# A change to a kernel

A Trainium2 kernel in raw Bass. Each change is traced through the code before it is run; then its result is given, and at the end why.

## The inputs

From the reference program:

~~~python
kernel_name = 'mk_prb_d1_jaxref_r4_4d471f'
_drawn_inputs = setup_inputs
def setup_inputs(seed: int=0):
    np.random.seed(seed)
    _w = jnp.asarray
    def _L0_attn_setup():
        import jax, jax.numpy as jnp
        import numpy as np
        B, T, D, N, R = (2, 512, 256, 16, 64)
        key = jax.random.key(seed)
        ks = jax.random.split(key, 8)
        sc = 0.02
        return {'x': jax.random.normal(ks[0], (B, T, D), jnp.float32), 'W_in': jax.random.normal(ks[1], (2 * D, D), jnp.float32) * sc, 'conv_w': jax.random.normal(ks[2], (D, 3), jnp.float32) * sc, 'W_x': jax.random.normal(ks[3], (R + 2 * N, D), jnp.float32) * sc, 'W_dt': jax.random.normal(ks[4], (D, R), jnp.float32) * sc, 'b_dt': jnp.ones((D,), jnp.float32), 'A_log': jnp.full((D, N), -2.0, jnp.float32), 'D_param': jnp.ones((D,), jnp.float32), 'W_C': jax.random.normal(ks[5], (D, N), jnp.float32) * sc, 'W_out': jax.random.normal(ks[6], (D, D), jnp.float32) * sc}
    _L0_attn_in = _L0_attn_setup()
    def _L0_ffn_setup():
        import jax, jax.numpy as jnp
        import numpy as np
        B, C, D = (2, 512, 256)
        I = 512
        E, K = (8, 2)
        CF = 1.25
        key = jax.random.key(seed)
        k1, k2, k3, k4 = jax.random.split(key, 4)
        scale = 0.02
        return {'hidden_states': jax.random.normal(k1, (B, C, D), jnp.float32), 'Wg': jax.random.normal(k2, (E, D), jnp.float32) * scale, 'W1': jax.random.normal(k3, (E, D, 2 * I), jnp.float32) * scale, 'W2': jax.random.normal(k4, (E, I, D), jnp.float32) * scale}
    _L0_ffn_in = _L0_ffn_setup()
    _d = {'L0_attn_x': _L0_attn_in['x'], 'L0_attn_W_in': _L0_attn_in['W_in'], 'L0_attn_conv_w': _L0_attn_in['conv_w'], 'L0_attn_W_x': _L0_attn_in['W_x'], 'L0_attn_W_dt': _L0_attn_in['W_dt'], 'L0_attn_b_dt': _L0_attn_in['b_dt'], 'L0_attn_A_log': _L0_attn_in['A_log'], 'L0_attn_D_param': _L0_attn_in['D_param'], 'L0_attn_W_C': _L0_attn_in['W_C'], 'L0_attn_W_out': _L0_attn_in['W_out'], 'L0_ffn_Wg': _L0_ffn_in['Wg'], 'L0_ffn_W1': _L0_ffn_in['W1'], 'L0_ffn_W2': _L0_ffn_in['W2']}
    _x0 = _d['L0_attn_x']
    _d['L0_attn_x'] = jax.random.normal(jax.random.fold_in(jax.random.key(seed), 1), (1, 4096, 256), dtype=_x0.dtype)
    del _x0
    return _d
def setup_inputs(seed=0):
    import zlib
    import numpy as np
    out = dict(_drawn_inputs(seed))
    spreads = {'L0_attn_b_dt': (1.0, 0.6), 'L0_attn_A_log': (-2.0, 0.6), 'L0_attn_D_param': (1.0, 0.6)}
    factors = {'L0_attn_W_in': 8.0,
     'L0_attn_conv_w': 8.0,
     'L0_attn_W_x': 8.0,
     'L0_attn_W_C': 8.0,
     'L0_attn_W_out': 8.0,
     'L0_ffn_Wg': 29.056,
     'L0_ffn_W1': 25.376,
     'L0_ffn_W2': 25.32}
    for name, (base, spread) in spreads.items():
        noise = np.random.default_rng([zlib.crc32(name.encode()), seed]).standard_normal(out[name].shape)
        drawn = base * np.exp(spread * noise) if base else spread * noise
        out[name] = jnp.asarray(drawn.astype(out[name].dtype))
    for name, factor in factors.items():
        out[name] = (out[name] * factor).astype(out[name].dtype)
    return out
~~~

## The kernel

This version passes the check below. Parts that the changes do not touch are left out, as marked.

~~~python
import concourse.bass as bass
from concourse import mybir
from contextlib import ExitStack
P = 128
T, D, NS, R = 4096, 256, 16, 64
NE, F, CAP = 8, 512, 1280
TC = 512
NCH, TPC, KD = T // TC, TC // P, D // P
QT = 256
NQ, NA = CAP // QT, F // P
NU = KD * NS
EPS = 1e-5
RC = R + NS
CW, CB, CA, CD, CEND = 0, 6, 8, 40, 42
OUT_OF_BOUNDS = 16384
DX = D + 2
def build(nc, x, w_in, w_out, w_x, w_dtc, wg, par, w1, w2, out):
    f32, f32r, bf16 = mybir.dt.float32, mybir.dt.float32r, mybir.dt.bfloat16
    i32, u32 = mybir.dt.int32, mybir.dt.uint32
    ALU, ACT, AX = mybir.AluOpType, mybir.ActivationFunctionType, mybir.AxisListType.X
    table_in = nc.dram_tensor("expert_in", [NE * CAP, DX], f32, kind="Internal").ap()
    table_out = nc.dram_tensor("expert_out", [2 * T, D], f32, kind="Internal").ap()
    ctx = ExitStack()
    with ctx:
        def sb(name, shape, dt=f32):
            return ctx.enter_context(nc.sbuf_tensor(name, shape, dt))
        def sem(name):
            return ctx.enter_context(nc.semaphore(name))
        ident = sb("ident", [P, P])
        identb = sb("identb", [P, P], bf16)
        before = sb("before", [P, P], bf16)
        onesb = sb("onesb", [P, P], bf16)
        select = sb("select", [3 * NS, NS, P], bf16)
        desc = sb("desc", [P, TPC, NE])
        w_in_sb = sb("w_in_sb", [P, KD, 2 * D])
        w_out_sb = sb("w_out_sb", [P, KD, D])
        w_x_sb = sb("w_x_sb", [P, KD, R + 2 * NS])
        w_dtc_sb = sb("w_dtc_sb", [RC, D])
# ... lines 39 to 49 left out
        xn = [region[:, 2048 + h * TPC * DX:2048 + (h + 1) * TPC * DX].rearrange("p (j d) -> p j d", d=DX) for h in range(2)]
        xnT = [region[:, 4112 + h * 1024:5136 + h * 1024].rearrange("p (k t) -> p k t", t=TC) for h in range(2)]
        zeros = region[:, 6160:6160 + NZ]
        decay = region[:, 0:4096].rearrange("p (u t) -> p u t", t=TC)
        state = region[:, 4096:8192].rearrange("p (g u t) -> p g u t", u=4, t=TC)
        rows = region[:, 0:4096].rearrange("p (h j k d) -> p h j k d", h=2, j=TPC, d=D)
        stats = sb("stats", [P, TPC, 6])
        mv = sb("mv", [P, TPC, 2])
        sd = sb("sd", [P, TPC])
        rstd = sb("rstd", [P, TPC])
        lg = sb("lg", [P, TPC, NE])
        lg2 = sb("lg2", [P, TPC, NE])
        eq = sb("eq", [P, TPC, NE])
        top = sb("top", [P, TPC, 2])
        code = sb("code", [P, TPC, 2])
        hot = sb("hot", [P, TPC, 2, NE])
        hotb = sb("hotb", [P, TPC, NE], bf16)
        base = sb("base", [P, NE])
        pos = sb("pos", [P, TPC, NE])
        hotpos = sb("hotpos", [P, TPC, 2, NE])
        slot = sb("slot", [P, TPC, 2])
        over = sb("over", [P, TPC, 2])
        tmp2 = sb("tmp2", [P, TPC, 2])
        sidx = [sb(f"sidx{h}", [P, TPC * 2], i32) for h in range(2)]
        xs = sb("xs", [P, KD, TC])
        proj = sb("proj", [RC, TC])
        dt = sb("dt", [P, KD, TC])
        uu = sb("uu", [P, KD, TC])
        cc = sb("cc", [P, KD, TC])
        dx = sb("dx", [P, KD, TC])
        yy = sb("yy", [P, KD, TC])
        sp = sb("sp", [P, TC])
        bsplit = sb("bsplit", [P, TPC, 3 * NS], bf16)
        brest = sb("brest", [P, TPC, NS])
        bT = sb("bT", [3 * NS, TC], bf16)
        drive = sb("drive", [P, 4, TC])
        carry = sb("carry", [P, NU])
        hsum = sb("hsum", [P, TC])
        xres = w_in_sb[:, :, :].rearrange("p k (j d) -> p (k j) d", d=D)
        w1_raw = sb("w1_raw", [P, KD, 2 * F])
        w1_hi = sb("w1_hi", [P, KD, 2 * F], f32r)
        w1_lo = sb("w1_lo", [P, KD, 2 * F], f32r)
        w2_sb = sb("w2_sb", [P, NA, D])
        xe = [sb(f"xe{b}", [P, QT // P, DX]) for b in range(3)]
        xe_hi = sb("xe_hi", [P, KD, QT], f32r)
        xe_lo = sb("xe_lo", [P, KD, QT], f32r)
        hh = [sb(f"hh{b}", [P, NA, QT]) for b in range(3)]
        eo = [sb(f"eo{b}", [P, QT // P, D]) for b in range(3)]
        second = sb("second", [P, QT // P])
        oidx = [sb(f"oidx{q}", [P, QT // P], i32) for q in range(NQ)]
        ps = ctx.enter_context(nc.psum_tensor("ps", [P, 8, 512], f32))
        ps_t = ps[:, 0:2, :]
        ps_x = ps[:, 2:4, :]
        ps_z = ps[:, 4:6, :].rearrange("p b (j d) -> p (b j) d", d=D)
        ps_l = ps[:, 6, 0:TPC * NE].rearrange("p (j e) -> p j e", e=NE)
        ps_r = ps[:, 7, 0:TPC * NE].rearrange("p (j e) -> p j e", e=NE)
        ps_c = ps[:, 7, TPC * NE:(TPC + 1) * NE]
        ps_h = ps[:, 0:4, :].rearrange("p a (g t) -> p a g t", t=QT)
        ps_b = ps[:, 4:6, :]
        m0 = ps[:, 6, :]
# ... lines 110 to 119 left out
        S = {n: sem(n) for n in names}
# ... lines 121 to 126 left out
        def wait(eng, name, value):
            if isinstance(value, int) and value <= 0:
                return
            eng.wait_ge(S[name] if isinstance(name, str) else name, value)
        def buffer(it, q):
            return BUF[q], it * BUF.count(BUF[q]) + BUF[:q].count(BUF[q])
        def settle(eng):
            eng.sem_inc(S["settled"], 1)
        def x_rows(c, n=TPC):
            return x[bass.ds(c * TC, n * P), :].rearrange("(j p) d -> p j d", p=P)
        block = ctx.enter_context(nc.Block())
        @block.sync
        def _(sp_):
            e = sp_
            def load_x(c, h):
                e.dma_start(xin[h], x_rows(c)).then_inc(d_xin[h], 16)
# ... lines 143 to 154 left out
            def load_w1(i):
                e.dma_start(w1_raw[:, :, :], w1[bass.ds(i * P, P), :].rearrange("p (k f) -> p k f", k=KD)).then_inc(S["d_raw"], 16)
            def load_w2(i):
                e.dma_start(w2_sb[:, :, :], w2[bass.ds(i * P, P), :].rearrange("p (a d) -> p a d", a=NA)).then_inc(S["d_w2"], 16)
            def load_xe(i, q):
                src = table_in[bass.ds(i * CAP + q * QT, QT), :].rearrange("(j p) d -> p j d", p=P)
                e.dma_start(xe[BUF[q]][:, :, :], src).then_inc(d_xe[BUF[q]], 16)
            load_w1(0)
            load_w2(0)
# ... lines 164 to 166 left out
            def next_xe(it, q):
                wait(e, "pe_t", it * NQ + (q - 1))
                wait(e, "v_oidx", it * NQ + (q - 1))
                load_xe(it + q // NQ, q % NQ)
            def step(it, first, last):
                if not first:
                    wait(e, "pe_s2", it * NQ)
                    load_w2(it)
                    wait(e, "g_x", it)
                    e.dma_start(xres, x_rows(it - 1)).then_inc(S["d_xr"], 16)
                next_xe(it, 2)
                if not last:
                    wait(e, "v_wlo", it * NA + NA)
                    load_w1(it + 1)
                for q in range(3, NQ if last else NQ + 2):
                    next_xe(it, q)
# ... lines 183 to 188 left out
            for b in range(3):
                e.wait_ge(d_send[b], 32 * NE * BUF.count(b))
            wait(e, "g_y", 2 * NCH)
            wait(e, "v_scan", NCH * NU)
            with e.Fori(0, NCH // 2) as i:
                for h in range(2):
# ... lines 195 to 200 left out
        def _(g):
            cnt = [0]
            def inc(ins):
                cnt[0] += 1
                ins.then_inc(S["const_ready"], 1)
# ... lines 206 to 246 left out
            def drive_job(J, m):
                wait(g, "v_dt", J + 1)
                wait(g, "g_y", J - 1)
                g.tensor_tensor(uu[:, m, :], dt[:, m, :], xs[:, m, :], ALU.mult).then_inc(S["g_u"], 1)
                g.tensor_scalar(dx[:, m, :], xs[:, m, :], par_sb[:, CD + m:CD + m + 1], 0.0, ALU.mult, ALU.add).then_inc(S["g_u"], 1)
# ... lines 252 to 269 left out
            def y_job(it, m):
                J = it * 2 + m
                wait(g, "g_group", it * 8 + 4 * (m + 1))
                wait(g, "a_c", J + 1)
                wait(g, "pe_op", it * 2)
                g.tensor_tensor(hsum[:, :], hsum[:, :], cc[:, m, :], ALU.mult).then_inc(S["g_y_step"], 1)
                wait(g, "g_y_step", J + 1)
                g.tensor_tensor(yy[:, m, :], hsum[:, :], dx[:, m, :], ALU.add).then_inc(S["g_y"], 1)
            def add_x(c):
                wait(g, "v_op", c * 2 + 2)
                wait(g, "d_xr", (c + 1) * 16)
                zc = z[:, bass.ds(c * TPC, TPC), :]
                g.tensor_tensor(zc, zc, xres, ALU.add).then_inc(S["g_x"], 1)
            def send(it, q):
                b, before_ = buffer(it, q)
                wait(g, "a_eo", it * NQ + (q + 1))
                wait(g, "v_oidx", it * NQ + (q + 1))
                settle(g)
                for j in range(QT // P):
                    g.indirect_dma_start(table_out, bass.IndirectOffsetOnAxis(ap=oidx[q][:, j:j + 1].bitcast(u32), axis=0),
                                         eo[b][:, j, :], None, bounds_check=2 * T - 1, oob_is_err=False).then_inc(d_send[b], 16)
            drive_job(0, 0)
            def step(it, first, last):
                group.n = 0
                drive_job(it * 2 + 1, 1)
                for G in range(8):
                    if G in (0, 1) and not first:
                        send(it - 1, 3 + G)
                    if G == 3:
                        if first:
                            wait(g, "zero_out", 16 * ZERO_OUT_DMAS)
                        send(it, 0)
                    group(it, G)
                    if G == 3:
                        y_job(it, 0)
                    if G == 4 and not first:
                        add_x(it - 1)
                    if G == 4:
                        send(it, 1)
                    if G == 5 and not last:
                        drive_job(it * 2 + 2, 0)
                    if G == 6:
                        send(it, 2)
                y_job(it, 1)
                assert group.n == G_STEPS
# ... lines 315 to 322 left out
        def _(a):
# ... lines 324 to 328 left out
            wait(a, "d_par", 16)
            a.activation(a_neg[:, :], par_sb[:, CA:CA + NU], ACT.Exp).then_inc(S["a_aneg"], 1)
            def deviation(c):
                a.wait_ge(S["var_ready"], c + 1)
                a.activation(sd[:, :], mv[:, :, 1], ACT.Sqrt).then_inc(S["sd_ready"], 1)
            def keep_xnT(c, h):
                a.wait_ge(S["t_done"], c + 1)
                a.wait_ge(S["z_done"], c + 1)
                a.activation(xnT[h], ps_t, ACT.Copy).then_inc(S["xnT_ready"], 1)
            def keep_xc(c):
                a.wait_ge(S["xc_done"], c + 1)
                a.activation(xc[:, :, bass.ds(c * TC + 1, TC)], ps_x, ACT.Copy).then_inc(S["xc_kept"], 1)
            deviation(0)
            keep_xnT(0, 0)
# ... lines 343 to 354 left out
            def split_w(i, q4, part):
                if q4 is not None:
                    wait(a, "pe_s1", q4 + part + 1)
                if part == 0:
                    wait(a, "d_raw", i * 16 + 16)
                dst = w1_hi[:, :, :].rearrange("p k (g f) -> p k g f", g=2)[:, :, :, part * P:(part + 1) * P]
                src = w1_raw[:, :, :].rearrange("p k (g f) -> p k g f", g=2)[:, :, :, part * P:(part + 1) * P]
                for k in range(KD):
                    a.activation(dst[:, k], src[:, k], ACT.Copy).then_inc(S["a_whi"], 1)
            def dt_job(J, m):
                b = par_sb[:, CB + m:CB + m + 1]
                wait(a, "pe_dt", J + 1)
                wait(a, "v_dt", J)
                wait(a, "g_u", 2 * J - 2)
                a.activation(sp[:, :], m0, ACT.Abs, bias=b).then_inc(S["a_abs"], 1)
                a.activation(dt[:, m, :], m0, ACT.Relu, bias=b).then_inc(S["a_dt_read"], 1)
                wait(a, "a_abs", J + 1)
                a.activation(sp[:, :], sp[:, :], ACT.Exp, scale=-1.0).then_inc(S["a_ex"], 1)
                wait(a, "a_ex", J + 1)
                a.activation(sp[:, :], sp[:, :], ACT.Ln, bias=1.0).then_inc(S["a_lg"], 1)
            def c_job(J, m):
                wait(a, "pe_c", J + 1)
                wait(a, "g_y", J - 1)
                a.activation(cc[:, m, :], m0, ACT.Copy).then_inc(S["a_c"], 1)
            def silu_xs(c):
                wait(a, "v_conv", c * 2 + 2)
                a.activation(xs[:, :, :], xs[:, :, :], ACT.Silu).then_inc(S["a_xs"], 1)
            def proj_out(c):
                wait(a, "pe_xd", c + 1)
                a.activation(proj[:, :], m0[0:RC, :], ACT.Copy).then_inc(S["a_proj"], 1)
            def bt_out(c):
                wait(a, "pe_bt", c + 1)
                a.activation(bT[:, :], m0b[0:3 * NS, 0:TC], ACT.Copy).then_inc(S["a_bt"], 1)
            a.wait_ge(S["idx_ready"], NCH)
            a.activation(gap[:, :], gap[:, :], ACT.Exp).then_inc(S["a_gate"], 1)
# ... lines 390 to 394 left out
            c_job(0, 0)
            bt_out(0)
            wait(a, "rows_sent", 2 + NCH)
            wait(a, "z_done", 2 + NCH)
            def high(it, q):
                wait(a, "pe_t", it * NQ + (q + 1))
                a.activation(xe_hi[:, :, :], m0.rearrange("p (k t) -> p k t", t=QT), ACT.Copy).then_inc(S["a_hi"], 1)
            def exps(it, n):
                for _ in range(min(n, NU - exps.u)):
                    u = exps.u
                    exps.u += 1
                    if u % NS == 0:
                        wait(a, "v_dt", it * 2 + (u // NS + 1))
                    wait(a, "v_scan", it * NU + (u - 7))
                    a.activation(decay[:, u % 8, :], dt[:, u // NS, :], ACT.Exp, scale=a_neg[:, u:u + 1]).then_inc(S["a_exp"], 1)
            def eo_out(it, q):
                b, uses = buffer(it, q)
                wait(a, "pe_s2", it * NQ + (q + 1))
                wait(a, d_send[b], uses * 32)
                a.activation(eo[b][:, :, :], m1.rearrange("p (j d) -> p j d", d=D), ACT.Copy).then_inc(S["a_eo"], 1)
            high(0, 0)
            def step(it, first, last):
                exps.u = 0
                exps(it, 4)
                for q in range(NQ):
                    if q >= 2:
                        eo_out(it, q - 2)
                    elif not first:
                        eo_out(it - 1, q + 3)
                    if q == 0:
                        dt_job(it * 2 + 1, 1)
                    if q == 2 and not last:
                        proj_out(it + 1)
                    exps(it, 2)
                    if q == 0:
                        c_job(it * 2 + 1, 1)
                    if q == 3 and not last:
                        dt_job(it * 2 + 2, 0)
                        c_job(it * 2 + 2, 0)
                    exps(it, 2 if q else 1)
                    if q == 1:
                        zc = z[:, bass.ds(it * TPC, TPC), :]
                        if not last:
                            silu_xs(it + 1)
                        a.activation(zc, zc, ACT.Silu).then_inc(S["a_z"], 1)
                    wait(a, "pe_s1", it * (NQ * NA) + NA * (q + 1))
                    wait(a, "pe_s2", it * NQ + (q - 1))
                    a.activation(hh[BUF[q]][:, :, :], ps_h[:, :, 0, :], ACT.Gelu).then_inc(S["a_gelu"], 1)
                    if q < NQ - 1:
                        high(it, q + 1)
                    elif not last:
                        high(it + 1, 0)
                        for part in range(NA):
                            split_w(it + 1, it * (NQ * NA) + 4 * NA, part)
                    exps(it, 3 if q < 2 else 2)
                exps(it, NU)
                if not last:
                    bt_out(it + 1)
# ... lines 453 to 467 left out
        def _(v):
            def statistics(c, h, n):
                v.wait_ge(d_xin[h], n * 16 + 16)
                for j in range(TPC):
                    v.bn_stats(stats[:, j, :], xin[h][:, j, :]).then_inc(S["v_self"], 1)
                v.wait_ge(S["v_self"], c * V0 + TPC)
                settle(v)
                for j in range(TPC):
                    v.bn_aggr(mv[:, j, :], stats[:, j, :]).then_inc(S["v_self"], 1)
                v.wait_ge(S["v_self"], c * V0 + 2 * TPC)
                v.tensor_scalar(mv[:, :, 1], mv[:, :, 1], EPS, None, ALU.add).then_inc(S["var_ready"], 1)
            def normalise(c, h):
                v.wait_ge(S["sd_ready"], c + 1)
                v.reciprocal(rstd[:, :], sd[:, :]).then_inc(S["v_self"], 1)
                v.wait_ge(S["v_self"], c * V0 + 2 * TPC + 1)
                v.wait_ge(S["rows_sent"], c + 1)
                for j in range(TPC):
                    last = v.tensor_scalar(xn[h][:, j, 0:D], xin[h][:, j, :], mv[:, j, 0:1], rstd[:, j:j + 1],
                                           ALU.subtract, ALU.mult)
                last.then_inc(S["xn_ready"], 1)
            def route(c, h):
                n = [0]
                def link(ins):
                    n[0] += 1
                    ins.then_inc(S["g_self"], 1)
                    v.wait_ge(S["g_self"], c * VR + n[0])
                def bc(ap):
                    return ap.unsqueeze(2).to_broadcast([P, TPC, NE])
                v.wait_ge(S["lg_done"], c + 1)
                link(v.tensor_copy(lg[:, :, :], ps_l))
                for k, src in enumerate((lg, lg2)):
# ... lines 499 to 503 left out
                    if k == 0:
                        link(v.scalar_tensor_tensor(lg2[:, :, :], hot[:, :, 0, :], -3.0e38, lg[:, :, :], ALU.mult, ALU.add))
                v.tensor_tensor(hotb[:, :, :], hot[:, :, 0, :], hot[:, :, 1, :], ALU.add).then_inc(S["hot_ready"], 1)
                v.tensor_tensor(gap[:, bass.ds(c * TPC, TPC)], top[:, :, 1], top[:, :, 0], ALU.subtract)
                v.tensor_copy(xn[h][:, :, D], tag[:, bass.ds(c * TPC, TPC)])
# ... lines 509 to 517 left out
                v.scalar_tensor_tensor(sidx[h][:, :].rearrange("p (j k) -> p j k", k=2), code[:, :, :], -float(CAP), tmp2[:, :, :],
                                       ALU.mult, ALU.add).then_inc(S["idx_ready"], 1)
                v.wait_ge(S["z_done"], c + 3)
                v.tensor_copy(z[:, bass.ds(c * TPC, TPC), :], ps_z).then_inc(S["z_kept"], 1)
# ... lines 522 to 535 left out
            route(NCH - 1, 1)
            def conv(c):
                wait(v, "g_u", c * 4)
                wait(v, "xc_kept", 1 + NCH)
                n = c * 4
                for tap in range(3):
                    for m in range(KD):
                        src = xc[:, m, bass.ds(c * TC + tap, TC)]
                        w = par_sb[:, CW + 3 * m + tap:CW + 3 * m + tap + 1]
                        if tap == 0:
                            v.tensor_scalar(xs[:, m, :], src, w, None, ALU.mult).then_inc(S["v_conv_step"], 1)
                        else:
                            v.wait_ge(S["v_conv_step"], n + (2 * (tap - 1) + m + 1))
                            v.scalar_tensor_tensor(xs[:, m, :], src, w, xs[:, m, :], ALU.mult, ALU.add)\
                             .then_inc(S["v_conv_step" if tap == 1 else "v_conv"], 1)
            def b_split(c):
                src = m0[:, 0:TPC * NS].rearrange("p (j n) -> p j n", n=NS)
                hi, mid, lo = (bsplit[:, :, r * NS:(r + 1) * NS] for r in range(3))
                wait(v, "pe_b", c + 1)
                v.tensor_copy(hi, src).then_inc(S["v_bs_step"], 1)
                v.wait_ge(S["v_bs_step"], c * 3 + 1)
                v.tensor_tensor(brest[:, :, :], src, hi, ALU.subtract).then_inc(S["v_bs_step"], 1)
                v.wait_ge(S["v_bs_step"], c * 3 + 2)
                v.tensor_copy(mid, brest[:, :, :]).then_inc(S["v_bs_step"], 1)
                v.wait_ge(S["v_bs_step"], c * 3 + 3)
                v.tensor_tensor(lo, brest[:, :, :], mid, ALU.subtract).then_inc(S["v_bs"], 1)
            def dt_out(J, m):
                wait(v, "a_lg", J + 1)
                v.scalar_tensor_tensor(dt[:, m, :], dt[:, m, :], 1e-5, sp[:, :], ALU.add, ALU.add).then_inc(S["v_dt"], 1)
            def split_w(i, part):
                wait(v, "a_whi", i * (2 * NA) + 2 * (part + 1))
                for k in range(KD):
                    dst, raw, hi = (t[:, :, :].rearrange("p k (g f) -> p k g f", g=2)[:, k, :, part * P:(part + 1) * P]
                                    for t in (w1_lo, w1_raw, w1_hi))
                    last = v.tensor_tensor(dst, raw, hi, ALU.subtract)
                last.then_inc(S["v_wlo"], 1)
            conv(0)
            wait(v, "a_aneg", 1)
            v.tensor_scalar(a_neg[:, :], a_neg[:, :], -1.0, None, ALU.mult).then_inc(S["v_aneg"], 1)
            wait(v, "a_gate", 1)
            v.tensor_scalar(gate[:, :, 0], gap[:, :], 1.0, None, ALU.add).then_inc(S["v_gate"], 1)
            wait(v, "v_gate", 1)
            v.reciprocal(gate[:, :, 0], gate[:, :, 0]).then_inc(S["v_gate"], 1)
            wait(v, "v_gate", 2)
            v.tensor_tensor(gate[:, :, 1], gate[:, :, 0], gap[:, :], ALU.mult).then_inc(S["v_gate"], 1)
            wait(v, "v_gate", 3)
            v.tensor_tensor(gate[:, :, :], gate[:, :, :], kept[:, :, :], ALU.mult).then_inc(S["v_gate"], 1)
            b_split(0)
            for part in range(NA):
                split_w(0, part)
            dt_out(0, 0)
            wait(v, "rows_sent", 2 + NCH)
            wait(v, "z_done", 2 + NCH)
            def low(it, q):
                b, N = BUF[q], it * NQ + (q + 1)
                wait(v, "a_hi", N)
                v.tensor_tensor(xe_lo[:, :, :], m0.rearrange("p (k t) -> p k t", t=QT), xe_hi[:, :, :],
                                ALU.subtract).then_inc(S["v_lo"], 1)
                v.tensor_scalar(second[:, :], xe[b][:, :, D + 1], desc[:, 0, bass.ds(it, 1)], float(T),
                                ALU.not_equal, ALU.mult).then_inc(S["v_tag"], 1)
                sb_, uses = buffer(it - 1, q)
                wait(v, d_send[sb_], (uses + 1) * 32)
                wait(v, "v_tag", N)
                v.scalar_tensor_tensor(oidx[q][:, :], xe[b][:, :, D], float(OUT_OF_BOUNDS), second[:, :],
                                       ALU.add, ALU.add).then_inc(S["v_oidx"], 1)
            def drive_unit(it, u):
                if u % NS == 0:
                    wait(v, "g_u", (it * 2 + (u // NS + 1)) * 2)
                wait(v, "pe_bc", it * NU + (u + 1))
                v.tensor_tensor(drive[:, u % 4, :], ps_b[:, u % 2, :], uu[:, u // NS, :], ALU.mult).then_inc(S["v_drive"], 1)
            def units(it, n):
                for _ in range(n):
                    u = units.u
                    units.u += 1
                    if u + 1 < NU:
                        drive_unit(it, u + 1)
                    if u % 4 == 0:
                        wait(v, "g_group", it * 8 + (u // 4 - 1))
                    wait(v, "a_exp", it * NU + (u + 1))
                    wait(v, "v_drive", it * NU + (u + 1))
                    v.tensor_tensor_scan(state[:, (u // 4) % 2, u % 4, :], decay[:, u % 8, :], drive[:, u % 4, :],
                                         carry[:, u:u + 1], ALU.mult, ALU.add).then_inc(S["v_scan"], 1)
            def project_out(c, half):
                wait(v, "pe_op", c * 2 + (half + 1))
                wait(v, "a_z", c + 1)
                zc = z[:, bass.ds(c * TPC + 2 * half, 2), :]
                v.tensor_tensor(zc, zc, m1.rearrange("p (j d) -> p j d", d=D), ALU.mult).then_inc(S["v_op"], 1)
            low(0, 0)
            def step(it, first, last):
                units.u = 0
                drive_unit(it, 0)
                for q in range(NQ):
                    units(it, 3 if q == 2 else 4)
                    if q == 0:
                        dt_out(it * 2 + 1, 1)
                    if q == 0 and not last:
                        conv(it + 1)
                    if q in (1, 2) and not first:
                        project_out(it - 1, q - 1)
                    if q == 2 and not last:
                        b_split(it + 1)
                    if q == 3 and not last:
                        dt_out(it * 2 + 2, 0)
                    wait(v, "a_gelu", it * NQ + (q + 1))
                    v.tensor_tensor(hh[BUF[q]][:, :, :], hh[BUF[q]][:, :, :], ps_h[:, :, 1, :], ALU.mult).then_inc(S["v_h"], 1)
                    if q < NQ - 1:
                        low(it, q + 1)
                    elif not last:
                        low(it + 1, 0)
                        for part in range(NA):
                            split_w(it + 1, part)
                    units(it, 3 if q < 3 else 2)
                assert units.u == NU
            step(0, True, False)
            with v.Fori(1, NCH - 1) as it:
                step(it, False, False)
            step(NCH - 1, False, True)
            for half in range(2):
# ... lines 654 to 656 left out
            with v.Fori(0, NCH // 2) as i:
                for h in range(2):
                    c = i * 2 + h
                    v.wait_ge(d_rows[h], i * 32 + 32)
                    for k in range(2):
                        for j in range(TPC):
                            gk = gate[:, bass.ds(c * TPC + j, 1), k]
                            zj = z[:, bass.ds(c * TPC + j, 1), :].rearrange("p j d -> p (j d)")
                            if k == 0:
                                v.scalar_tensor_tensor(rows[:, h, j, 0, :], rows[:, h, j, 0, :], gk, zj, ALU.mult, ALU.add).then_inc(S["v_sum"], 1)
                            else:
                                v.wait_ge(S["v_sum"], c * TPC + (j + 1))
# ... lines 669 to 671 left out
        def _(pe):
# ... lines 673 to 676 left out
            def transpose_x(c, h):
                pe.wait_ge(S["xn_ready"], c + 1)
                for k in range(KD):
                    for j in range(TPC):
                        last = nc.tensor.transpose(ps_t[:, k, j * P:(j + 1) * P], xn[h][:, j, k * P:(k + 1) * P], ident[:, :])
                last.then_inc(S["t_done"], 1)
# ... lines 683 to 714 left out
            chunk(NCH - 1, 1, False)
            def dt_product(J, m, prev):
                wait(pe, *prev)
                mm(m0, w_dtc_sb[0:R, m * P:(m + 1) * P], proj[0:R, :], start=True, stop=True).then_inc(S["pe_dt"], 1)
            def c_product(J, m):
                wait(pe, "a_dt_read", J + 1)
                mm(m0, w_dtc_sb[R:RC, m * P:(m + 1) * P], proj[R:RC, :], start=True, stop=True).then_inc(S["pe_c"], 1)
            def x_dbl(c, prev):
                wait(pe, *prev)
                wait(pe, "a_xs", c + 1)
                for k in range(KD):
                    last = mm(m0[0:RC, :], w_x_sb[:, k, 0:RC], xs[:, k, :], start=k == 0, stop=k == KD - 1)
                last.then_inc(S["pe_xd"], 1)
            def b_product(c):
                wait(pe, "a_proj", c + 1)
                for j in range(TPC):
                    for k in range(KD):
                        last = mm(m0[:, j * NS:(j + 1) * NS], xs[:, k, j * P:(j + 1) * P], w_x_sb[:, k, RC:RC + NS], start=k == 0, stop=k == KD - 1)
                last.then_inc(S["pe_b"], 1)
            def b_transpose(c, prev):
                wait(pe, *prev)
                wait(pe, "v_bs", c + 1)
                settle(pe)
                for j in range(TPC):
                    last = nc.tensor.transpose(m0b[0:3 * NS, j * P:(j + 1) * P], bsplit[:, j, :], identb[:, :])
                last.then_inc(S["pe_bt"], 1)
# ... lines 741 to 749 left out
            def transposes(it, q, prev):
                wait(pe, *prev)
                b, uses = buffer(it, q)
                wait(pe, d_xe[b], (uses + 1) * 16)
                for k in range(KD):
                    for j in range(QT // P):
                        last = nc.tensor.transpose(m0[:, k * QT + j * P:k * QT + (j + 1) * P], xe[b][:, j, k * P:(k + 1) * P], ident[:, :])
                last.then_inc(S["pe_t"], 1)
            def broadcast(it, n=1):
                for _ in range(n):
                    u = broadcast.u
                    if u == NU:
                        return
                    broadcast.u += 1
                    if u == 0:
                        wait(pe, "a_bt", it + 1)
                    wait(pe, "v_drive", it * NU + (u - 1))
                    mm(ps_b[:, u % 2, :], select[:, u % NS, :], bT[:, :], start=True, stop=True).then_inc(S["pe_bc"], 1)
            def first_product(it, q, a):
                if a == 0:
                    wait(pe, "v_h", it * NQ + q)
                    wait(pe, "v_lo", it * NQ + (q + 1))
                if q == 0:
                    wait(pe, "v_wlo", it * NA + (a + 1))
                for part in range(2):
                    c0 = part * F + a * P
                    n = 0
                    for k in range(KD):
                        for w, xx in ((w1_hi, xe_hi), (w1_hi, xe_lo), (w1_lo, xe_hi)):
                            last = mm(ps_h[:, a, part, :], w[:, k, c0:c0 + P], xx[:, k, :], start=n == 0, stop=n == 3 * KD - 1)
                            n += 1
                last.then_inc(S["pe_s1"], 1)
            def second_product(it, q, j):
                if j == 0:
                    wait(pe, "v_h", it * NQ + (q + 1))
                    if q == 0:
                        wait(pe, "d_w2", it * 16 + 16)
                for a in range(NA):
                    last = mm(m1[:, j * D:(j + 1) * D], hh[BUF[q]][:, a, j * P:(j + 1) * P], w2_sb[:, a, :], start=a == 0, stop=a == NA - 1)
                if j == QT // P - 1:
                    last.then_inc(S["pe_s2"], 1)
            def out_product(c, half):
                wait(pe, "g_y", c * 2 + 2)
                for j in range(2):
                    t0 = (2 * half + j) * P
                    for m in range(KD):
                        last = mm(m1[:, j * D:(j + 1) * D], yy[:, m, t0:t0 + P], w_out_sb[:, m, :], start=m == 0, stop=m == KD - 1)
                last.then_inc(S["pe_op"], 1)
            transposes(0, 0, ("a_bt", 1))
            def step(it, first, last):
                broadcast.u = 0
                for q in range(NQ):
                    for a in range(NA):
                        first_product(it, q, a)
                        if q == 0 and a == 0:
                            dt_product(it * 2 + 1, 1, ("a_bt", it + 1))
                            if not first:
                                wait(pe, "v_lo", it * NQ + 1)
                        if q == 0 and a == 2:
                            c_product(it * 2 + 1, 1)
                        if q in (1, 2) and a == 1 and not first:
                            wait(pe, "a_eo", it * NQ + (q - 1))
                            out_product(it - 1, q - 1)
                        if q == 2 and a == 0 and not last:
                            x_dbl(it + 1, ("v_lo", it * NQ + 3))
                        if q == 2 and a == 2 and not last:
                            b_product(it + 1)
                        if q == 3 and a == 1 and not last:
                            dt_product(it * 2 + 2, 0, ("v_lo", it * NQ + 4))
                        if q == 3 and a == 2 and not last:
                            c_product(it * 2 + 2, 0)
                        broadcast(it)
                    if q == 0:
                        transposes(it, 1, ("a_c", it * 2 + 2))
                    elif q == 2 and not last:
                        transposes(it, 3, ("v_bs", it + 2))
                    elif q == 3 and not last:
                        transposes(it, 4, ("a_c", it * 2 + 3))
                    elif q < NQ - 1:
                        transposes(it, q + 1, ("v_lo", it * NQ + (q + 1)))
                    elif not last:
                        transposes(it + 1, 0, ("v_lo", it * NQ + NQ))
                    broadcast(it)
                    if q in (1, 2) and not first:
                        wait(pe, "v_op", (it - 1) * 2 + q)
                    else:
                        wait(pe, "a_eo", it * NQ + (q - 1))
                    for j in range(QT // P):
                        if q:
                            second_product(it, q - 1, j)
                        elif not first:
                            second_product(it - 1, NQ - 1, j)
                        if j == 0 or q < 2:
                            broadcast(it)
                assert broadcast.u == NU
                if not last:
                    b_transpose(it + 1, ("v_lo", it * NQ + (NQ + 1)))
            step(0, True, False)
            with pe.Fori(1, NCH - 1) as it:
# ... lines 849 to 857 left out
N_CONST = 18
ZERO_DMAS = 12
NZ = NE * CAP * DX // P // ZERO_DMAS
ZERO_OUT_DMAS = 16
NZO = 2 * T * D // P // ZERO_OUT_DMAS
BUF = (0, 1, 0, 1, 2)
V0 = 2 * TPC + 1
VR = 19
G_STEPS = 22
def kernel(**inputs):
# ... lines 868 to 870 left out
    def cols(w):
        w = np.asarray(w)
        return np.ascontiguousarray(w.reshape(KD, P, -1).transpose(1, 0, 2))
# ... lines 874 to 891 left out
    aps = [nc.dram_tensor(n, a.shape, f32, kind="ExternalInput").ap() for n, a in arrays.items()]
    out = nc.dram_tensor("out", [T, D], f32, kind="ExternalOutput").ap()
# ... lines 894 to 897 left out
~~~

## The check

Each version is built for the chip and then run in the instruction-level simulator with its race detector on. The run must end, and the outputs must be finite and agree with the reference within bounds. A version can fail by a data race, a semaphore race, a deadlock, NaN or inf, wrong values, a read of memory that it has not written, or a refusal by the build. The simulator fills memory that was never written with NaN and refuses most reads of bytes that still belong to an earlier tile. The race detector takes semaphore waits and drains, with what follows from them, as order. Queue order serves between TensorE's matmuls and transposes, except in the row-tile case below; on another engine it does not order a compute instruction's write after an earlier compute instruction's read, whatever the distance. It also counts as data races, when nothing orders them, two engines on one PSUM bank and 32-partition quadrant, reads included; two matmuls from different row tiles of one tiling mode into one bank and quadrant; and two Pool instructions in which different Q7 cores both read or both write the same 16 partitions, the cores being counted from each operand's start partition. A wait on an engine's compute instruction covers its earlier compute instructions. Most reads of SBUF or PSUM bytes last written under another tensor's name are refused, padding included.

## Change 1, to the kernel above

~~~diff
--- before.py
+++ after.py
@@ -28,8 +28,6 @@
             return ctx.enter_context(nc.semaphore(name))
         ident = sb("ident", [P, P])
         identb = sb("identb", [P, P], bf16)
-        before = sb("before", [P, P], bf16)
-        onesb = sb("onesb", [P, P], bf16)
         select = sb("select", [3 * NS, NS, P], bf16)
         desc = sb("desc", [P, TPC, NE])
         w_in_sb = sb("w_in_sb", [P, KD, 2 * D])
@@ -53,36 +51,55 @@
         decay = region[:, 0:4096].rearrange("p (u t) -> p u t", t=TC)
         state = region[:, 4096:8192].rearrange("p (g u t) -> p g u t", u=4, t=TC)
         rows = region[:, 0:4096].rearrange("p (h j k d) -> p h j k d", h=2, j=TPC, d=D)
-        stats = sb("stats", [P, TPC, 6])
-        mv = sb("mv", [P, TPC, 2])
-        sd = sb("sd", [P, TPC])
-        rstd = sb("rstd", [P, TPC])
-        lg = sb("lg", [P, TPC, NE])
-        lg2 = sb("lg2", [P, TPC, NE])
-        eq = sb("eq", [P, TPC, NE])
-        top = sb("top", [P, TPC, 2])
-        code = sb("code", [P, TPC, 2])
-        hot = sb("hot", [P, TPC, 2, NE])
-        hotb = sb("hotb", [P, TPC, NE], bf16)
+        cc = sb("cc", [P, KD, TC])
+        cc_flat = cc[:, :, :].rearrange("p m t -> p (m t)")
+        used = [0]
+        def small(shape, dt=f32):
+            n = 1
+            for d in shape[1:]:
+                n *= d
+            words = n // 2 if dt == bf16 else n
+            ap = cc_flat[:, used[0]:used[0] + words]
+            used[0] += words
+            assert used[0] <= KD * TC
+            if dt == bf16:
+                ap = ap.bitcast(bf16)
+            if len(shape) == 3:
+                return ap.rearrange("p (a b) -> p a b", b=shape[2])
+            if len(shape) == 4:
+                return ap.rearrange("p (a b c) -> p a b c", b=shape[2], c=shape[3])
+            return ap
+        before = small([P, P], bf16)
+        onesb = small([P, P], bf16)
+        stats = small([P, TPC, 6])
+        mv = small([P, TPC, 2])
+        sd = small([P, TPC])
+        rstd = small([P, TPC])
+        lg = small([P, TPC, NE])
+        lg2 = small([P, TPC, NE])
+        eq = small([P, TPC, NE])
+        top = small([P, TPC, 2])
+        code = small([P, TPC, 2])
+        hot = small([P, TPC, 2, NE])
+        hotb = small([P, TPC, NE], bf16)
         base = sb("base", [P, NE])
-        pos = sb("pos", [P, TPC, NE])
-        hotpos = sb("hotpos", [P, TPC, 2, NE])
-        slot = sb("slot", [P, TPC, 2])
-        over = sb("over", [P, TPC, 2])
-        tmp2 = sb("tmp2", [P, TPC, 2])
+        pos = small([P, TPC, NE])
+        hotpos = small([P, TPC, 2, NE])
+        slot = small([P, TPC, 2])
+        over = small([P, TPC, 2])
+        tmp2 = small([P, TPC, 2])
         sidx = [sb(f"sidx{h}", [P, TPC * 2], i32) for h in range(2)]
         xs = sb("xs", [P, KD, TC])
         proj = sb("proj", [RC, TC])
         dt = sb("dt", [P, KD, TC])
         uu = sb("uu", [P, KD, TC])
-        cc = sb("cc", [P, KD, TC])
         dx = sb("dx", [P, KD, TC])
         yy = sb("yy", [P, KD, TC])
         sp = sb("sp", [P, TC])
         bsplit = sb("bsplit", [P, TPC, 3 * NS], bf16)
         brest = sb("brest", [P, TPC, NS])
         bT = sb("bT", [3 * NS, TC], bf16)
-        drive = sb("drive", [P, 4, TC])
+        drive = sb("drive", [P, 3, TC])
         carry = sb("carry", [P, NU])
         hsum = sb("hsum", [P, TC])
         xres = w_in_sb[:, :, :].rearrange("p k (j d) -> p (k j) d", d=D)
@@ -91,12 +108,13 @@
         w1_lo = sb("w1_lo", [P, KD, 2 * F], f32r)
         w2_sb = sb("w2_sb", [P, NA, D])
         xe = [sb(f"xe{b}", [P, QT // P, DX]) for b in range(3)]
-        xe_hi = sb("xe_hi", [P, KD, QT], f32r)
-        xe_lo = sb("xe_lo", [P, KD, QT], f32r)
+        xe_hi = [sb(f"xe_hi{b}", [P, KD, QT], f32r) for b in range(2)]
+        xe_lo = [sb(f"xe_lo{b}", [P, KD, QT], f32r) for b in range(2)]
         hh = [sb(f"hh{b}", [P, NA, QT]) for b in range(3)]
         eo = [sb(f"eo{b}", [P, QT // P, D]) for b in range(3)]
         second = sb("second", [P, QT // P])
-        oidx = [sb(f"oidx{q}", [P, QT // P], i32) for q in range(NQ)]
+        oidx_sb = sb("oidx", [P, NQ, QT // P], i32)
+        oidx = [oidx_sb[:, q, :] for q in range(NQ)]
         ps = ctx.enter_context(nc.psum_tensor("ps", [P, 8, 512], f32))
         ps_t = ps[:, 0:2, :]
         ps_x = ps[:, 2:4, :]
@@ -398,7 +416,7 @@
             wait(a, "z_done", 2 + NCH)
             def high(it, q):
                 wait(a, "pe_t", it * NQ + (q + 1))
-                a.activation(xe_hi[:, :, :], m0.rearrange("p (k t) -> p k t", t=QT), ACT.Copy).then_inc(S["a_hi"], 1)
+                a.activation(xe_hi[q % 2][:, :, :], m0.rearrange("p (k t) -> p k t", t=QT), ACT.Copy).then_inc(S["a_hi"], 1)
             def exps(it, n):
                 for _ in range(min(n, NU - exps.u)):
                     u = exps.u
@@ -437,12 +455,13 @@
                         if not last:
                             silu_xs(it + 1)
                         a.activation(zc, zc, ACT.Silu).then_inc(S["a_z"], 1)
-                    wait(a, "pe_s1", it * (NQ * NA) + NA * (q + 1))
-                    wait(a, "pe_s2", it * NQ + (q - 1))
-                    a.activation(hh[BUF[q]][:, :, :], ps_h[:, :, 0, :], ACT.Gelu).then_inc(S["a_gelu"], 1)
                     if q < NQ - 1:
                         high(it, q + 1)
-                    elif not last:
+                    wait(a, "pe_s2", it * NQ + (q - 1))
+                    for half in range(2):
+                        wait(a, "pe_s1", (it * NQ + q) * NA + (2 * half + 2))
+                        a.activation(hh[BUF[q]][:, 2 * half:2 * half + 2, :], ps_h[:, 2 * half:2 * half + 2, 0, :], ACT.Gelu).then_inc(S["a_gelu"], 1)
+                    if q == NQ - 1 and not last:
                         high(it + 1, 0)
                         for part in range(NA):
                             split_w(it + 1, it * (NQ * NA) + 4 * NA, part)
@@ -589,7 +608,7 @@
             def low(it, q):
                 b, N = BUF[q], it * NQ + (q + 1)
                 wait(v, "a_hi", N)
-                v.tensor_tensor(xe_lo[:, :, :], m0.rearrange("p (k t) -> p k t", t=QT), xe_hi[:, :, :],
+                v.tensor_tensor(xe_lo[q % 2][:, :, :], m0.rearrange("p (k t) -> p k t", t=QT), xe_hi[q % 2][:, :, :],
                                 ALU.subtract).then_inc(S["v_lo"], 1)
                 v.tensor_scalar(second[:, :], xe[b][:, :, D + 1], desc[:, 0, bass.ds(it, 1)], float(T),
                                 ALU.not_equal, ALU.mult).then_inc(S["v_tag"], 1)
@@ -602,7 +621,8 @@
                 if u % NS == 0:
                     wait(v, "g_u", (it * 2 + (u // NS + 1)) * 2)
                 wait(v, "pe_bc", it * NU + (u + 1))
-                v.tensor_tensor(drive[:, u % 4, :], ps_b[:, u % 2, :], uu[:, u // NS, :], ALU.mult).then_inc(S["v_drive"], 1)
+                wait(v, "v_scan", it * NU + (u - 2))
+                v.tensor_tensor(drive[:, u % 3, :], ps_b[:, u % 2, :], uu[:, u // NS, :], ALU.mult).then_inc(S["v_drive"], 1)
             def units(it, n):
                 for _ in range(n):
                     u = units.u
@@ -613,7 +633,7 @@
                         wait(v, "g_group", it * 8 + (u // 4 - 1))
                     wait(v, "a_exp", it * NU + (u + 1))
                     wait(v, "v_drive", it * NU + (u + 1))
-                    v.tensor_tensor_scan(state[:, (u // 4) % 2, u % 4, :], decay[:, u % 8, :], drive[:, u % 4, :],
+                    v.tensor_tensor_scan(state[:, (u // 4) % 2, u % 4, :], decay[:, u % 8, :], drive[:, u % 3, :],
                                          carry[:, u:u + 1], ALU.mult, ALU.add).then_inc(S["v_scan"], 1)
             def project_out(c, half):
                 wait(v, "pe_op", c * 2 + (half + 1))
@@ -625,26 +645,31 @@
                 units.u = 0
                 drive_unit(it, 0)
                 for q in range(NQ):
-                    units(it, 3 if q == 2 else 4)
+                    units(it, (3, 3, 3, 2, 3)[q])
                     if q == 0:
                         dt_out(it * 2 + 1, 1)
-                    if q == 0 and not last:
-                        conv(it + 1)
                     if q in (1, 2) and not first:
                         project_out(it - 1, q - 1)
                     if q == 2 and not last:
                         b_split(it + 1)
+                    if q == 0 and not last:
+                        conv(it + 1)
+                    if q < NQ - 1:
+                        low(it, q + 1)
+                    units(it, (1, 1, 0, 1, 1)[q])
+                    for half in range(2):
+                        wait(v, "a_gelu", (it * NQ + q) * 2 + (half + 1))
+                        hc = hh[BUF[q]][:, 2 * half:2 * half + 2, :]
+                        v.tensor_tensor(hc, hc, ps_h[:, 2 * half:2 * half + 2, 1, :], ALU.mult).then_inc(S["v_h"], 1)
+                        if half == 0:
+                            units(it, 1)
                     if q == 3 and not last:
                         dt_out(it * 2 + 2, 0)
-                    wait(v, "a_gelu", it * NQ + (q + 1))
-                    v.tensor_tensor(hh[BUF[q]][:, :, :], hh[BUF[q]][:, :, :], ps_h[:, :, 1, :], ALU.mult).then_inc(S["v_h"], 1)
-                    if q < NQ - 1:
-                        low(it, q + 1)
-                    elif not last:
+                    if q == NQ - 1 and not last:
                         low(it + 1, 0)
                         for part in range(NA):
                             split_w(it + 1, part)
-                    units(it, 3 if q < 3 else 2)
+                    units(it, (2, 2, 2, 2, 1)[q])
                 assert units.u == NU
             step(0, True, False)
             with v.Fori(1, NCH - 1) as it:
@@ -766,8 +791,9 @@
                     wait(pe, "v_drive", it * NU + (u - 1))
                     mm(ps_b[:, u % 2, :], select[:, u % NS, :], bT[:, :], start=True, stop=True).then_inc(S["pe_bc"], 1)
             def first_product(it, q, a):
+                if a % 2 == 0:
+                    wait(pe, "v_h", (it * NQ + q) * 2 + (a // 2 - 1))
                 if a == 0:
-                    wait(pe, "v_h", it * NQ + q)
                     wait(pe, "v_lo", it * NQ + (q + 1))
                 if q == 0:
                     wait(pe, "v_wlo", it * NA + (a + 1))
@@ -775,13 +801,13 @@
                     c0 = part * F + a * P
                     n = 0
                     for k in range(KD):
-                        for w, xx in ((w1_hi, xe_hi), (w1_hi, xe_lo), (w1_lo, xe_hi)):
+                        for w, xx in ((w1_hi, xe_hi[q % 2]), (w1_hi, xe_lo[q % 2]), (w1_lo, xe_hi[q % 2])):
                             last = mm(ps_h[:, a, part, :], w[:, k, c0:c0 + P], xx[:, k, :], start=n == 0, stop=n == 3 * KD - 1)
                             n += 1
                 last.then_inc(S["pe_s1"], 1)
             def second_product(it, q, j):
                 if j == 0:
-                    wait(pe, "v_h", it * NQ + (q + 1))
+                    wait(pe, "v_h", (it * NQ + q) * 2 + 2)
                     if q == 0:
                         wait(pe, "d_w2", it * 16 + 16)
                 for a in range(NA):
@@ -801,34 +827,28 @@
                 for q in range(NQ):
                     for a in range(NA):
                         first_product(it, q, a)
-                        if q == 0 and a == 0:
+                        if (q, a) == (0, 0):
                             dt_product(it * 2 + 1, 1, ("a_bt", it + 1))
-                            if not first:
-                                wait(pe, "v_lo", it * NQ + 1)
-                        if q == 0 and a == 2:
+                        if (q, a) == (0, 1):
                             c_product(it * 2 + 1, 1)
-                        if q in (1, 2) and a == 1 and not first:
+                        if (q, a) == (0, 3):
+                            transposes(it, 1, ("a_c", it * 2 + 2))
+                        if (q, a) == (1, 1):
+                            transposes(it, 2, ("v_lo", it * NQ + 2))
+                        if q in (1, 2) and a == 2 and not first:
                             wait(pe, "a_eo", it * NQ + (q - 1))
                             out_product(it - 1, q - 1)
-                        if q == 2 and a == 0 and not last:
+                        if (q, a) == (2, 0) and not last:
                             x_dbl(it + 1, ("v_lo", it * NQ + 3))
-                        if q == 2 and a == 2 and not last:
+                        if (q, a) == (2, 1) and not last:
                             b_product(it + 1)
-                        if q == 3 and a == 1 and not last:
-                            dt_product(it * 2 + 2, 0, ("v_lo", it * NQ + 4))
-                        if q == 3 and a == 2 and not last:
-                            c_product(it * 2 + 2, 0)
+                        if (q, a) == (3, 1):
+                            transposes(it, 4, ("v_lo", it * NQ + 4))
+                        if (q, a) == (3, 3) and not last:
+                            dt_product(it * 2 + 2, 0, ("v_lo", it * NQ + 5))
                         broadcast(it)
-                    if q == 0:
-                        transposes(it, 1, ("a_c", it * 2 + 2))
-                    elif q == 2 and not last:
-                        transposes(it, 3, ("v_bs", it + 2))
-                    elif q == 3 and not last:
-                        transposes(it, 4, ("a_c", it * 2 + 3))
-                    elif q < NQ - 1:
-                        transposes(it, q + 1, ("v_lo", it * NQ + (q + 1)))
-                    elif not last:
-                        transposes(it + 1, 0, ("v_lo", it * NQ + NQ))
+                    if q == NQ - 1 and not last:
+                        transposes(it + 1, 0, ("a_c", it * 2 + 3))
                     broadcast(it)
                     if q in (1, 2) and not first:
                         wait(pe, "v_op", (it - 1) * 2 + q)
@@ -839,6 +859,10 @@
                             second_product(it, q - 1, j)
                         elif not first:
                             second_product(it - 1, NQ - 1, j)
+                        if q == 2 and j == 1:
+                            transposes(it, 3, ("v_bs", it + 2) if not last else ("v_lo", it * NQ + 3))
+                        if q == 3 and j == 0 and not last:
+                            c_product(it * 2 + 2, 0)
                         if j == 0 or q < 2:
                             broadcast(it)
                 assert broadcast.u == NU
~~~

### Trace

1. Diff inventory.
   - `before`, `onesb` and the routing scratch (`stats` to `tmp2`, without `base`) move into slices of `cc`, through `small`.
   - `drive` goes from 4 slots to 3. `xe_hi` and `xe_lo` become two buffers each, picked by `q % 2`. `oidx` becomes one tensor with NQ slices.
   - ScalarE: `high(it, q + 1)` moves before the Gelu, and the Gelu splits into two halves, so `a_gelu` counts 2 per quarter.
   - VectorE: `low` uses the pairs, `drive_unit` gains a `v_scan` wait, the unit counts change, `low(it, q+1)` moves before the product, and `v_h` counts 2 per quarter.
   - TensorE: new `v_h` values, new places for `m0` users (`dt_product`, `c_product`, `transposes`, `b_product`) and for `out_product`, and new waits for `dt_product` and `transposes`.

2. Scratch in `cc`. The words are before 64, onesb 64, stats 24, mv 8, sd 4, rstd 4, lg 32, lg2 32, eq 32, top 8, code 8, hot 64, hotb 16, pos 32, hotpos 64, slot 8, over 8, tmp2 8. They sum to 480, under 1024. Does `c_job(0, 0)` overwrite live scratch? It waits `pe_c` 1. `c_product` waits `a_dt_read`, and the projection it reads needs `xs`, which follows `v_conv`, incremented by VectorE after `route(NCH - 1, 1)`. A wait on an engine's compute instruction covers its earlier compute instructions, so the printed VectorE and TensorE readers are finished. ScalarE's read of `mv` is followed by `sd_ready`, which VectorE waits on before that chain. Parts of the route and chunk code are left out. On the printed lines this closes, and space shrinks.

3. Halved counters. `a_gelu`: at it=0, q=0 VectorE waits 1 and 2, and ScalarE gives one per half. At q=4 the values are 9 and 10. `v_h`: `first_product(0, 1, 0)` waits (1)*2-1 = 1, the first half of q=0, banks 0 and 1 of `ps_h`. At a=2 it waits 2, banks 2 and 3. At it=1, q=0 it waits 9 and 10. `second_product` waits both halves. The Gelu halves wait `pe_s1` 2 and 4, then 6 and 8. ScalarE and VectorE touch the same bank only in the order Gelu, then product. Closed.

4. Unit counts. Per q they are 3+1+1+2 = 7, then 7, 3+0+1+2 = 6, 2+1+1+2 = 6, 3+1+1+1 = 6, a total of 32 = NU. The assert holds.

5. Three `drive` slots. Within a step, unit u waits `v_scan` it*32+u-2, so scan u-3 is finished, and it used the same slot. At the step boundary the global index shifts because 32 % 3 = 2. Is the slot still safe?
   - Unit 0 of it=1 writes slot 0, last read by scan 30. The wait value 30 covers only scans 0 to 29. `low(1, 0)` runs after scan 30 and waits its own `v_tag`, which covers scan 30.
   - Unit 1 of it=1 writes slot 1, last read by scan 31. The wait is `v_scan` 31, scans 0 to 30. `pe_bc` 34 comes from a broadcast that waits `v_drive` 32, and drive 31 was issued before scan 31. `g_group` is waited only after `drive_unit(it, 1)`. No printed wait covers scan 31.
   This is a write after an earlier read on VectorE with no order, a data race, provided the run reaches it=1.

6. `m0` schedule at it=0, quarters 0 to 2.
   - TensorE q=0: dt at a=0, c at a=1 (after `a_dt_read` 2), transposes(0,1) at a=3 after `a_c` 2. ScalarE q=0: `dt_job(1)`, `c_job(1)`, then `high(0, 1)` on `pe_t` 2. VectorE `low(0, 1)` follows. `conv(1)` waits `g_u` 4, which GpSimd gives after `v_dt` 2, from the `dt_out` issued just before. No cycle.
   - q=1: transposes(0,2) at a=1 waits `v_lo` 2. `high(0, 2)` comes after `silu_xs(1)`, whose `v_conv` 4 is issued before `low(0, 1)`. Closes.
   - q=2: `x_dbl(1)` waits `v_lo` 3, then `b_product` waits `a_proj`. ScalarE runs `proj_out(1)` early in q=2. `b_split(1)` gives `v_bs` 2, and transposes(0,3) after the second product gives `pe_t` 4. `high(0, 3)` and `low(0, 3)` follow, `v_lo` 4. Closes.

7. Quarter 3 at it=0. TensorE issues transposes(0,4) at (3,1) after `v_lo` 4, giving `pe_t` 5. At (3,3) it issues `dt_product(it * 2 + 2, 0, ("v_lo", it * NQ + 5))`, so it waits `v_lo` 5. Who gives `v_lo` 5? `low(0, q)` is increment q+1, so `low(0, 4)`, which VectorE issues in q=3. Its first wait is `wait(v, "a_hi", N)` with N = 5. `a_hi` 5 comes from `high(0, 4)` on ScalarE.

8. Where does ScalarE issue `high(0, 4)`? At q=3 its order is `eo_out(0, 1)`, `exps(it, 2)`, then `if q == 3 and not last: dt_job(it*2 + 2, 0)` and `c_job(it*2 + 2, 0)`, then `exps`, and only then `if q < NQ - 1: high(it, q + 1)`. Is the dt block moved by the diff? The hunk starts below it and its offset (437 to 455, 18 lines) equals that of the previous hunk (398 to 416), so these lines are unchanged. `dt_job(2, 0)` waits `pe_dt` 3.

9. Could another matmul give `pe_dt` 3? `dt_product` for J=0 gives 1 and J=1 at (0,0) gives 2. The third is J=2 at (3,3), behind `v_lo` 5. So ScalarE waits for TensorE (`pe_dt` 3), TensorE for VectorE (`v_lo` 5), and VectorE for ScalarE (`a_hi` 5). The Trainium skill's architecture overview says each engine has its own instruction stream, synchronized only through semaphores, and ScalarE's queue is strict FIFO, so `high(0, 4)` cannot pass the blocked `dt_job`. The cycle closes on every schedule. Before the change, dt waited `v_lo` 4 and the last transpose followed `c_product`, which matched this ScalarE order.

10. Remaining places. The `xe_hi`/`xe_lo` pairs at wrap: q=4 and next q=0 share buffer 0. `high(it+1, 0)` follows the q=4 Gelu halves, which wait for all of q=4's `pe_s1`, so the readers are finished. `transposes(it + 1, 0)` waits `a_c`, after the last `m0` read. Both close.

11. Weighing. Two faults stand: a three-engine wait cycle in q=3 of the very first step, certain on every schedule, and the unordered reuse of `drive` slot 1 at it=1. The cycle blocks all three engines in it=0, so the it=1 accesses are never reached. The forecast is that the run stops with ScalarE on `pe_dt` 3, TensorE on `v_lo` 5 and VectorE on `a_hi` 5.

Verdict before the run: it deadlocks (chance of passing: 2 in 100).

### Result

The version deadlocked.

~~~text
DeadlockException: Deadlock detected!
simulate(): machine quiescent with 16 timeline(s) still parked — deadlock:
  Core 0: DVE waits for ACT, ACT waits for PE, PE waits for DVE.
  The program has branches, so an instruction said to be still to come may never run.
  Core 0: DVE is stuck at I-2406 (TensorTensor, kernel.py:611): a_hi (Sem136) is 4 and must be >= 5. ACT I-1160 (Activation, kernel.py:419) would add 1, but comes 11 instructions after I-1145, where ACT is stuck; 10 more instructions would add to it.
  Core 0: ACT is stuck at I-1145 (EventSemaphore, just before kernel.py:387): pe_dt (Sem130) is 2 and must be >= 3. PE I-4072 (Matmult, kernel.py:743) would add 1, but PE is stuck at it; 3 more instructions would add to it.
  Core 0: PE is stuck at I-4072 (Matmult, kernel.py:743): v_lo (Sem152) is 4 and must be >= 5. DVE I-2406 (TensorTensor, kernel.py:611) would add 1, but DVE is stuck at it; 10 more 
~~~

## Trying a fix

Steps 7 to 9 found it: ACT lacks `pe_dt` 3, PE lacks `v_lo` 5, DVE lacks `a_hi` 5. A repair needs ScalarE's `high(it, 4)` before `dt_job`; behind the Gelu halves matches VectorE's `dt_out`. Step 5's `drive` boundary race is mended too.

~~~diff
--- before.py
+++ after.py
@@ -447,7 +447,4 @@
                     if q == 0:
                         c_job(it * 2 + 1, 1)
-                    if q == 3 and not last:
-                        dt_job(it * 2 + 2, 0)
-                        c_job(it * 2 + 2, 0)
                     exps(it, 2 if q else 1)
                     if q == 1:
@@ -462,4 +459,7 @@
                         wait(a, "pe_s1", (it * NQ + q) * NA + (2 * half + 2))
                         a.activation(hh[BUF[q]][:, 2 * half:2 * half + 2, :], ps_h[:, 2 * half:2 * half + 2, 0, :], ACT.Gelu).then_inc(S["a_gelu"], 1)
+                    if q == 3 and not last:
+                        dt_job(it * 2 + 2, 0)
+                        c_job(it * 2 + 2, 0)
                     if q == NQ - 1 and not last:
                         high(it + 1, 0)
@@ -622,5 +622,5 @@
                     wait(v, "g_u", (it * 2 + (u // NS + 1)) * 2)
                 wait(v, "pe_bc", it * NU + (u + 1))
-                wait(v, "v_scan", it * NU + (u - 2))
+                wait(v, "v_scan", it * NU + max(u - 2, 0))
                 v.tensor_tensor(drive[:, u % 3, :], ps_b[:, u % 2, :], uu[:, u // NS, :], ALU.mult).then_inc(S["v_drive"], 1)
             def units(it, n):
~~~

`high(it, 4)` needs only `transposes(it, 4)`, so `v_lo` 5 and then `pe_dt` 3 arrive. The q=3 Gelu halves need products that precede `dt_product`, and `c_product` needs no later Gelu. With `max(u - 2, 0)`, units 0 and 1 wait for every scan of the previous step, all issued earlier. The unit, `exps` and broadcast counts also close in the later quarters. The main risk is a race or a tail count in left-out lines. Chance of passing: 77 in 100.

The patched version passed the check.

The run confirms the patch, not run on a chip: the wait cycle is gone and the check passes. It cures both faults and keeps the change's aims. The q=3 `dt_job` and `c_job` no longer run ahead of that quarter's Gelu halves. At a step's start, `max(u - 2, 0)` asks unit 0 for one scan more than its slot needs. Neither hunk was tested alone, so the run does not prove the `drive` hunk necessary. Moving ScalarE's `dt_job` is not the only way to break the cycle: by the waits, TensorE's `dt_product` and `c_product` could instead go back ahead of `transposes(it, 4)`, as before the change (not run).

## Why change 1 failed

The deciding rule is that an engine's later increment cannot pass its own blocked wait. The Trainium skill's architecture overview says engines have separate streams joined only by semaphores, and its PSUM page calls the ScalarE and VectorE queues strict FIFO.

Before the change, `transposes(it, 4, ("a_c", it * 2 + 3))` followed `c_product`, which matched the ScalarE order. Four `drive` slots divided the 32 units of a step. A chip would hang as well (not run).

The trace in hindsight. The cause was reached: steps 7 to 9 decided it.

Step 2's "space shrinks" holds for the scratch move alone, not for the whole change. `xe_hi` and `xe_lo` add 4096 bytes per partition, while `drive` gives back 2048 and the scratch 480 × 4 = 1920. Declared bytes grow by 128. The build still fitted, since the simulator ran. Step 2 also rested partly on left-out chunk and route lines.

Step 5's second fault, the reuse of `drive` slot 1 at it=1, lay behind the deadlock, and no run showed it alone. The patched version lacks it: `max(u - 2, 0)` gives 0 for u = 1, so the wait becomes `v_scan` 32 and covers scan 31.

To carry over. When a change reorders work on engines that wait for one another, list each engine's waits and increments in issue order for every stage of the loop, including the lines that the diff leaves alone. When a ring's length does not divide the units per step, check slot reuse across the step boundary as well.
